# A change to a kernel

A Trainium2 kernel in raw Bass. Each change is traced through the code before it is run; then its result is given, and at the end why.

## The inputs

The reference program's inputs, by name, type and shape:

~~~text
x: float32 [8, 128, 512]
itok_B_2_6: int32 [8]
itok_Bx16_0_63: int32 [8, 16]
itok_B_207_1644: int32 [8]
condB_codebook: float32 [8]
itok_B_3_7: int32 [8]
L0_cond_W_gate: float32 [1376, 512]
L0_cond_W_up: float32 [1376, 512]
L0_cond_W_down: float32 [512, 1376]
L0_cond_A_gate: float32 [1, 16, 16, 512]
L0_cond_B_gate: float32 [1, 16, 1376, 16]
L0_cond_A_up: float32 [1, 16, 16, 512]
L0_cond_B_up: float32 [1, 16, 1376, 16]
L0_cond_A_down: float32 [1, 16, 16, 1376]
L0_cond_B_down: float32 [1, 16, 512, 16]
L1_cond_Wq: float32 [4096, 512]
L1_cond_Wk: float32 [1024, 512]
L1_cond_Wv: float32 [1024, 512]
L1_cond_Wo: float32 [512, 4096]
L1_cond_q_norm_w: float32 [128]
L1_cond_k_norm_w: float32 [128]
L1_cond_k_cache: float32 [64, 32, 8, 128]
L1_cond_v_cache: float32 [64, 32, 8, 128]
L2_cond_weight: float32 [512, 512]
L2_cond_scale_log: float32 [512, 4, 1]
L2_cond_lora_A: float32 [64, 512]
L2_cond_lora_B: float32 [512, 64]
L3_cond_weight: float32 [8, 512, 512]
~~~

## The kernel

This version passes the check below. Parts that the changes do not touch are left out, as marked.

~~~python
from contextlib import ExitStack
import numpy as np
import concourse.bass as bass
from concourse import mybir
F32 = mybir.dt.float32
F32R = mybir.dt.float32r
BF16 = mybir.dt.bfloat16
I32 = mybir.dt.int32
ALU = mybir.AluOpType
ACT = mybir.ActivationFunctionType
AX_X = mybir.AxisListType.X
P = 128
B, T, HID = 8, 128, 512
C = HID // P
F = 1376
FC = 11
FTAIL = F - (FC - 1) * P
RANK = 16
HALF = 4
HT = HALF * T
FP = FC * P
CH = FC + 1
D, HQ, HK = 128, 32, 8
REP = HQ // HK
NPP, PSIZE = 16, 32
# ... lines 26 to 30 left out
QW = REP * D
# ... lines 32 to 37 stand in the diff
SCALE = 1.0 / float(np.sqrt(D))
# ... lines 39 to 46 left out
LOWEST = -3.0e38
class Unit:
    def __init__(self, turn, k):
        self.turn, self.k = turn, k
# ... lines 51 to 83 left out
def cond_resid_kernel(nc, ins, out):
    ctx = ExitStack()
    with ctx:
        def dram(name, shape):
            return nc.dram_tensor(name, shape, F32, kind="Internal").ap()
        def sem(name):
            return ctx.enter_context(nc.semaphore(name))
        def keep(name, shape, dt=F32):
            return ctx.enter_context(nc.sbuf_tensor(name, shape, dt))
# ... lines 93 to 98 stand in the diff
        ring1 = ctx.enter_context(nc.psum_tensor("ring1", [P, 512], F32))
        o_ps = ctx.enter_context(nc.psum_tensor("o_ps", [P, 512], F32))
# ... lines 101 to 109 stand in the diff
        mask = keep("mask", [P, B, KEYS], BF16)
        ident = keep("ident", [P, P])
        half_neg = keep("half_neg", [P, 8])
        idx = keep("idx", [1, B * NPP + 2 * B], I32)
        l0 = ExitStack()
        def l0_sb(name, shape, dt=F32):
            return l0.enter_context(nc.sbuf_tensor(name, shape, dt))
        xT_h = l0_sb("xT_h", [P, C, HT], F32R)
        xT_l = l0_sb("xT_l", [P, C, HT], F32R)
        w_raw = l0_sb("w_raw", [P, 2, 2 * C * P])
# ... lines 120 to 125 stand in the diff
        lad_h = l0_sb("lad_h", [P, 2, P], F32R)
        lad_l = l0_sb("lad_l", [P, 2, P], F32R)
        blk = l0_sb("blk", [P, 2 * HT], BF16)
        tb_h = l0_sb("tb_h", [P, 3, HT], F32R)
        tb_l = l0_sb("tb_l", [P, 3, HT], F32R)
        e_sb = l0_sb("e_sb", [P, 2, HT])
        wd_raw = l0_sb("wd_raw", [P, 3, HID])
# ... lines 133 to 147 stand in the diff
        def l1_sb(name, shape, dt=F32):
            return l1.enter_context(nc.sbuf_tensor(name, shape, dt))
# ... lines 150 to 156 left out
        xh = l1_sb("xh", [P, B, C, T], F32R)
        xl = l1_sb("xl", [P, B, C, T], F32R)
# ... lines 159 to 182 left out
        bias = l1_sb("bias", [P, 8])
# ... lines 184 to 187 left out
        def l2_sb(name, shape, dt=F32):
            return l2.enter_context(nc.sbuf_tensor(name, shape, dt))
# ... lines 190 to 196 left out
        w2_h = l2_sb("w2_h", [P, C, HID], F32R)
        w2_l = l2_sb("w2_l", [P, C, HID], F32R)
# ... lines 199 to 206 stand in the diff
        score max_begun topped biased exped inverted normed_v normed_s pt pth ptl pv
        vh_set vl_set vnh_set vnl_set oh ol y y_added
        w2_hi w2_lo w3_hi w3_lo x2T_done x2T_hi x2T_lo l2_done x3_added x3T_done x3T_hi x3T_lo l3_done x4_added stored""".split()
        S = {n: sem(n) for n in names}
        w_in = [sem(f"w_in_{n}") for n in range(2)]
        wd_in = [sem(f"wd_in_{n}") for n in range(3)]
        x_in = [sem(f"x_in_{n}") for n in range(2)]
        k_page_in = [sem(f"k_page_in_{b}") for b in range(B)]
# ... lines 215 to 235 left out
        def _(sp):
            def load(dst, src, s):
                sp.dma_start(dst, src).then_inc(s, 16)
# ... lines 239 to 261 left out
            def load_wd(q):
                hf, n = divmod(q, CH)
                r = wd_block(q)
                if r >= 3:
                    before = r - 3
                    sp.wait_ge(S["wd_lo"], before // FC * CH + before % FC + 1)
                if n == FC - 1:
                    sp.wait_ge(S["wd_zero"], hf + 1)
# ... lines 270 to 281 stand in the diff
            load_w(3)
            sp.wait_ge(S["xl_set"], C)
            load(xT_raw, ins["xT"][:, :, HT:], S["xT_in"])
            load(x_sb[:, 0:HALF, :], ins["x"][0:HALF].rearrange("b t n -> t b n"), x_in[0])
            for b in range(B):
                load(lbd[b * RANK:(b + 1) * RANK, :],
# ... lines 288 to 306 stand in the diff
            def load_k(u):
                if u.turn is None and u.k < B or u.turn is not None:
                    sp.wait_ge(k_page_in[u.seq], NPP * 16)
# ... lines 310 to 322 left out
            def load_wo(u, h):
                sp.dma_start(stage[:, h % 2, 0:HID],
                             ins["WoT"][bass.ds(u.head, 1), :, h, :].rearrange("a p n -> (a p) n")
# ... lines 326 to 333 stand in the diff
                    load_wqkv(first, 1)
                    load_k(first)
# ... lines 336 to 340 left out
                if n == 6:
                    for h in (0, 1):
                        sp.wait_ge(S["wqkv_l"], h + 3)
                        load_wo(first, h)
                if n == 8:
# ... lines 346 to 352 stand in the diff
                        sp.wait_ge(S["wqkv_l"], u.heads(C, h + 3))
                    else:
                        sp.wait_ge(S["wo_l"], u.heads(REP, h - 1))
# ... lines 356 to 384 left out
            for b in range(B):
                sp.wait_ge(S["x4_added"], b + 1)
                load(out[b, :, :], x_sb[:, b, :], S["stored"])
# ... lines 388 to 393 stand in the diff
            pool.dma_start(nw[:, 1, :], ins["kw"].partition_broadcast(P)).then_inc(S["nw_in"], 16)
            pool.iota(pos_i[:, :], pattern=[[0, B]], base=0, channel_multiplier=1).then_inc(S["iota_set"], 1)
            pool.iota(key_i[:, :], pattern=[[1, L]], base=0, channel_multiplier=0).then_inc(S["iota_set"], 1)
# ... lines 397 to 424 left out
            def copy_values(first, last):
                for n in range(first, last):
                    b, j = divmod(n, NPP)
                    pg = pool.value_load(idx[0:1, n:n + 1], min_val=0, max_val=63)
                    pool.dma_start(v_pages[b, j * PSIZE:(j + 1) * PSIZE, :, :].rearrange("s h d -> s (h d)"),
# ... lines 430 to 445 stand in the diff
                pool.wait_ge(S["vh_set"], u.count(1, 1))
                pool.tensor_tensor(vl[:, u.k % 2, :, :], v_raw[:, :, :], vh[:, u.k % 2, :, :].bitcast(F32), ALU.subtract
# ... lines 448 to 486 left out
        def _(act_e):
            def sines():
# ... lines 489 to 507 stand in the diff
                if n == 0:
# ... lines 509 to 527 left out
            def high_t(hf, k):
                act_e.wait_ge(S["t_masked"], 3 * hf + k + 1)
# ... lines 530 to 537 stand in the diff
                if n >= 2:
                    act_e.wait_ge(S["lad_used"], n - 1)
                act_e.activation(lad_h[:, n % 2, :].rearrange("p (b r) -> p b r", b=B), lad[:, :, n % FC, :], ACT.Copy
                                 ).then_inc(S["lad_hi"], 1)
# ... lines 542 to 553 left out
            def split_wqkv(u, c):
                if c == 0 and u.back(1):
                    act_e.wait_ge(S["kv_done"], u.count(1, 0))
                act_e.wait_ge(stage_in[c % 2], staged(u, "in", c))
                act_e.activation(wh[:, c, :], stage[:, c % 2, :], ACT.Copy).then_inc(S["wqkv_h"], 1)
            def split_wo(u, h):
                if h == 0 and u.back(1):
# ... lines 561 to 566 stand in the diff
                n = B * NPP + b
                a = act_e.value_load(idx[0:1, n:n + 1], min_val=0, max_val=15)
# ... lines 569 to 627 stand in the diff
            def new_wo(u, h):
# ... lines 629 to 724 left out
            def step(u):
# ... lines 726 to 735 left out
                normalise(u + -2, 1)
# ... lines 737 to 742 stand in the diff
                copy_k(u)
# ... lines 744 to 751 left out
# ... lines 752 to 758 stand in the diff
# ... lines 759 to 785 left out
        def _(pe):
            mm = nc.tensor.matmul
            pe.wait_ge(S["ident_set"], 2)
            def delta(g):
                if g:
                    pe.wait_ge(S["delta_copied"], g)
                else:
                    pe.wait_ge(S["l2_in"], 32)
                mm(ring[1][:, :], l2a[:, g * P:(g + 1) * P], l2b[:, :], start=True, stop=True).then_inc(S["delta"], 1)
            def three(out, parts, start, stop):
                k, last = 0, 3 * len(parts) - 1
                for (a_h, a_l), (b_h, b_l) in parts:
                    for a, b in ((a_h, b_h), (a_h, b_l), (a_l, b_h)):
# ... lines 799 to 840 stand in the diff
                q = hf * CH + k
                pe.wait_ge(S["wd_hi"], q + 1)
# ... lines 843 to 853 stand in the diff
                    if k == FC:
# ... lines 855 to 883 stand in the diff
                    pe.wait_ge(S["x1l"], b + 1)
                    pe.wait_ge(S["x1h"], b + 1)
# ... lines 886 to 894 left out
            def project_q(u):
# ... lines 896 to 899 left out
                elif u.k >= 1:
# ... lines 901 to 908 stand in the diff
                pe.wait_ge(S["q_copied"], u.count(1, 1))
                project(u, QW, 2 * D, "kv_done")
            def scores(u, h):
# ... lines 912 to 915 left out
                if h == 0:
                    for name in ("qh", "ql", "kch", "kcl", "knh", "knl"):
# ... lines 918 to 923 stand in the diff
# ... lines 924 to 977 left out
            def transpose_keys(u):
# ... lines 979 to 981 left out
# ... lines 982 to 988 stand in the diff
                    i = nc.tensor.transpose(ring[1][:, c * P:(c + 1) * P], k_raw[:, c, :], ident[:, :])
# ... lines 990 to 1064 left out
        def _(dve):
            v = nc.vector
            chain = [0]
            def then(ins):
                chain[0] += 1
                ins.then_inc(S["step_done"], 1)
                dve.wait_ge(S["step_done"], chain[0])
# ... lines 1072 to 1083 left out
            def reduce_angles(n):
# ... lines 1085 to 1090 left out
                then(v.scalar_tensor_tensor(red, turns, -PI_B, red, ALU.mult, ALU.add))
# ... lines 1092 to 1102 stand in the diff
                if n == 0:
# ... lines 1104 to 1118 left out
            def mask_t(hf, k):
                if k < 2:
# ... lines 1121 to 1131 stand in the diff
                dve.wait_ge(S["wd_hi"], q + 1)
                v.tensor_tensor(wd_l[:, q % 2, :], wd_source(q), wd_h[:, q % 2, :].bitcast(F32), ALU.subtract
                                ).then_inc(S["wd_lo"], 1)
# ... lines 1135 to 1148 stand in the diff
                dve.wait_ge(S["key_copied"], 1)
                then(v.tensor_scalar(nw[:, 0, :], nw[:, 0, :], SCALE, None, ALU.mult))
                v.memset(mask[:, :, L:KEYS], 0.0)
                for b in range(B):
                    i = v.tensor_scalar(mask[:, b, 0:L], key, lens[:, b:b + 1], NEG, ALU.is_ge, ALU.mult)
                i.then_inc(S["mask_ready"], 1)
# ... lines 1155 to 1162 left out
                    v.tensor_tensor(rope_tab[:, 2 * n, :, 64:128], cos, wide(n, 1), ALU.mult).then_inc(S["rope_ready"], 1)
# ... lines 1164 to 1167 left out
            def codebook():
                dve.wait_ge(S["code_in"], 16)
                then(v.tensor_reduce(cmax, code, AX_X, ALU.max, apply_absolute_value=True))
                then(v.tensor_scalar(cmax, cmax, 1e-8, None, ALU.max))
                then(v.reciprocal(cmax, cmax))
                then(v.tensor_scalar(code, code, cmax, None, ALU.mult))
# ... lines 1174 to 1190 stand in the diff
                        then(v.tensor_scalar(tmp, norm, t, code[:, 2 * n:2 * n + 1], ALU.is_le, ALU.mult))
# ... lines 1192 to 1196 left out
                elif part == 4:
# ... lines 1198 to 1204 stand in the diff
                                ).then_inc(S["act_lo"], 1)
                dve.wait_ge(S["lad_hi"], n + 1)
                v.tensor_tensor(lad_l[:, n % 2, :].rearrange("p (b r) -> p b r", b=B), lad[:, :, n % FC, :],
                                lad_h[:, n % 2, :].rearrange("p (b r) -> p b r", b=B).bitcast(F32), ALU.subtract
                                ).then_inc(S["lad_lo"], 1)
            def split_wqkv(u, c):
                dve.wait_ge(S["wqkv_h"], u.heads(C, c + 1))
                v.tensor_tensor(wl[:, c, :], stage[:, c % 2, :], wh[:, c, :].bitcast(F32), ALU.subtract
                                ).then_inc(S["wqkv_l"], 1)
            def split_wo(u, h):
# ... lines 1215 to 1271 stand in the diff
            def new_wo(u, h):
# ... lines 1273 to 1400 left out
            def step(u):
# ... lines 1402 to 1409 left out
                mask_max(u + -1, 1)
# ... lines 1411 to 1416 stand in the diff
                low_new_v(u)
# ... lines 1418 to 1480 left out
    def lora_in(a):
        return blocks(a[0].transpose(0, 2, 1))
# ... lines 1483 to 1519 left out
    ins = {k[3:]: nc.dram_tensor(k, a.shape, _mybir.dt.from_np(a.dtype), kind="ExternalInput").ap()
           for k, a in arrays.items()}
# ... lines 1522 to 1525 left out
~~~

## The check

Each version is built for the chip and then run in the instruction-level simulator with its race detector on. The run must end, and the outputs must be finite and agree with the reference within bounds. A version can fail by a data race, a semaphore race, a deadlock, NaN or inf, wrong values, a read of memory that it has not written, or a refusal by the build. The simulator fills memory that was never written with NaN and refuses most reads of bytes that still belong to an earlier tile. The race detector takes semaphore waits and drains, with what follows from them, as order. Queue order serves between TensorE's matmuls and transposes, except in the row-tile case below; on another engine it does not order a compute instruction's write after an earlier compute instruction's read, whatever the distance. It also counts as data races, when nothing orders them, two engines on one PSUM bank and 32-partition quadrant, reads included; two matmuls from different row tiles of one tiling mode into one bank and quadrant; and two Pool instructions in which different Q7 cores both read or both write the same 16 partitions, the cores being counted from each operand's start partition. A wait on an engine's compute instruction covers its earlier compute instructions. Most reads of SBUF or PSUM bytes last written under another tensor's name are refused, padding included.

## Change 1, to the kernel above

~~~diff
--- before.py
+++ after.py
@@ -32,6 +32,7 @@
 QKV = QW + 2 * D
 DEPTH = 4
 UNITS = HK * B
+SP_PAGES = 84
 LORA2 = 64
 NCODE = 8
 EPS = 1e-06
@@ -93,6 +94,7 @@
         k_pages = dram("k_pages", (B, L, HK, D))
         v_pages = dram("v_pages", (B, L, HK, D))
         w2_dram = dram("w2_dram", (P, C, HID))
+        scale_dram = dram("scale_dram", (2, C, HID))
         sc0 = ctx.enter_context(nc.psum_tensor("sc0", [P, 2, 512], F32))
         sc1 = ctx.enter_context(nc.psum_tensor("sc1", [P, 2, 512], F32))
         ring0 = ctx.enter_context(nc.psum_tensor("ring0", [P, 512], F32))
@@ -101,9 +103,10 @@
         proj_ps = ctx.enter_context(nc.psum_tensor("proj_ps", [P, 512], F32))
         score_ps = [sc0, sc1]
         ring = [ring0, ring1]
-        gate_ps = [sc0[:, 0, :], sc0[:, 1, :]]
-        up_ps = [sc1[:, 0, :], sc1[:, 1, :]]
-        seq_ps = [o_ps[:, :], proj_ps[:, :], sc0[:, 0, :], sc1[:, 0, :]]
+        gate_ps, up_ps = o_ps[:, :], proj_ps[:, :]
+        lad_ps = ring0[:, :]
+        seq_ps = [sc0[:, 0, :], sc0[:, 1, :], sc1[:, 0, :], sc1[:, 1, :]]
+        turn_ps = [ring1[:, :], o_ps[:, :], ring1[:, :], o_ps[:, :]] + seq_ps
         down_ps = [o_ps[:, :], proj_ps[:, :]]
         x_sb = keep("x_sb", [P, B, HID])
         rope_tab = keep("rope_tab", [P, 4, B, D])
@@ -120,6 +123,9 @@
         w_h = l0_sb("w_h", [P, 2, 2, C + 1, P], F32R)
         w_l = l0_sb("w_l", [P, 2, 2, C + 1, P], F32R)
         lb = l0_sb("lb", [P, 2, FP])
+        prep = l0_sb("prep", [P, 9, HID])
+        l2a = l0_sb("l2a", [LORA2, HID])
+        l2b = l0_sb("l2b", [LORA2, HID])
         act_h = l0_sb("act_h", [P, FC, HT], F32R)
         act_l = l0_sb("act_l", [P, FC, HT], F32R)
         lad = l0_sb("lad", [P, B, FC, RANK])
@@ -133,15 +139,13 @@
         lbd = l0_sb("lbd", [P, HID])
         wd_h = l0_sb("wd_h", [P, 2, HID], F32R)
         wd_l = l0_sb("wd_l", [P, 2, HID], F32R)
-        prep = l0_sb("prep", [P, 9, HID])
-        l2a = l0_sb("l2a", [LORA2, HID])
-        l2b = l0_sb("l2b", [LORA2, HID])
         small = l0_sb("small", [P, 40])
+        scales = l0_sb("scales", [P, 2, C * HID // P])
         len_i = l0_sb("len_i", [P, B], I32)
         pos_i = l0_sb("pos_i", [P, B], I32)
         nw = l0_sb("nw", [P, 3, D])
         key_i = e_sb[:, 1, :].bitcast(I32)
-        tb_raw = e_sb[:, 0, :]
+        tb_raw = prep[:, 8, :]
         xT_raw = x_sb[:, HALF:, :]
         l0.close()
         l1 = ExitStack()
@@ -199,8 +203,8 @@
         w3_l = l2_sb("w3_l", [P, 2, C, HID], F32R)
         l2.close()
         names = """idx_in xT_in lad_in lb_in lbd_in zero_set w_zero wd_zero xh_set xl_set w_hi w_lo wd_hi wd_lo wd_used lad_hi lad_lo t_masked t_hi t_lo act_f act_hi act_lo key_copied l2_in code_in nw_in len_in
-        ident_set iota_set blk_set const_set w2_put w2_in w2_ready delta delta_copied scale_exp w2_loaded
-        t_done gate_up exp_g ln_g sigmoid gated lad_used down x1_added
+        ident_set iota_set blk_set const_set w2_put w2_in w2_ready delta delta_copied sl_in scale_exp scale_inv scale_put w2_loaded
+        t_done gate_up silu lad_used down x1_added
         step_done ang_ready sin_ready rope_ready mask_ready x1T x1h x1l wqkv_h wqkv_l wo_h wo_l
         q_done kv_done q_copied k_copied q_sq k_sq q_ss k_ss q_var k_var q_pow k_pow
         qcos qsin qrope kcos ksin ksum krope kcT qT knT kch qh knh kcl ql knl
@@ -270,12 +274,31 @@
                 load(wd_raw[0:rows(n), r % 3, :], ins["WdT"][n * P:n * P + rows(n), :], wd_in[r % 3])
             copied = [0]
             def copy_keys(many):
-                for n in range(copied[0], min(copied[0] + many, B * NPP)):
+                for n in range(copied[0], min(copied[0] + many, SP_PAGES)):
                     b, j = divmod(n, NPP)
                     pg = sp.value_load(idx[0:1, n:n + 1], min_val=0, max_val=63)
                     load(k_pages[b, j * PSIZE:(j + 1) * PSIZE, :, :].rearrange("s h d -> s (h d)"),
                          ins["k_cache"][bass.ds(pg, 1), :, :, :].rearrange("a s h d -> (a s) (h d)"), k_page_in[b])
                 copied[0] += many
+            def load_group(g):
+                if g == 0:
+                    sp.wait_ge(S["scale_exp"], 1)
+                    sp.dma_start(scale_dram[0].rearrange("g (a n) -> (g a) n", n=C * HID // P), scales[:, 0, :]
+                                 ).then_inc(S["scale_put"], 16)
+                    sp.wait_ge(S["scale_inv"], 1)
+                    sp.dma_start(scale_dram[1].rearrange("g (a n) -> (g a) n", n=C * HID // P), scales[:, 1, :]
+                                 ).then_inc(S["scale_put"], 16)
+                    sp.wait_ge(S["rope_ready"], 4)
+                    sp.wait_ge(S["mask_ready"], 1)
+                    sp.wait_ge(S["scale_put"], 32)
+                else:
+                    sp.wait_ge(S["w2_ready"], g)
+                load(prep[:, 0, :], ins["W2T"][:, g, :], S["w2_in"])
+                load(prep[:, 1, :], scale_dram[0, g, :].partition_broadcast(P), S["w2_in"])
+                load(prep[:, 2, :], scale_dram[1, g, :].partition_broadcast(P), S["w2_in"])
+            def store_group(g):
+                sp.wait_ge(S["w2_ready"], g + 1)
+                sp.dma_start(w2_dram[:, g, :], prep[:, 4, :]).then_inc(S["w2_put"], 16)
             load_w(0)
             load_w(1)
             load_w(2)
@@ -288,19 +311,32 @@
                      ins["BdT"][bass.ds(adapter(b), 1), :, :].rearrange("a r f -> (a r) f"), S["lbd_in"])
             for q in range(4, CH):
                 load_w(q)
-                copy_keys(5)
+                if q == 5:
+                    load_group(0)
+                copy_keys(3)
+                if q == CH - 1:
+                    store_group(0)
+                    load_group(1)
             for n in range(3):
                 load_wd(n)
             load_w(CH)
             load_w(CH + 1)
-            for n in range(3, FC):
-                load_wd(n)
-                copy_keys(1)
+            load_wd(3)
+            copy_keys(3)
             sp.wait_ge(S["xl_set"], 2 * C)
             load(x_sb[:, HALF:, :], ins["x"][HALF:].rearrange("b t n -> t b n"), x_in[1])
             for q in range(CH + 2, 2 * CH):
                 load_w(q)
-                copy_keys(5)
+                n = q - CH + 2
+                load_wd(n if n < FC else n - FC + CH)
+                copy_keys(4)
+                if q == CH + 4:
+                    store_group(1)
+                    load_group(2)
+                if q == CH + 8:
+                    store_group(2)
+                    load_group(3)
+            store_group(3)
             def of_head(pages, u):
                 v = pages[u.seq, :, :, :].rearrange("(c p) h d -> p c (h d)", p=P)
                 return v[:, :, bass.ds(u.head * D, D)]
@@ -326,8 +362,9 @@
                              ).then_inc(stage_in[h % 2], 16)
             first = Unit(None, 0)
             for n in range(FC):
-                load_wd(CH + n)
-                copy_keys(1)
+                if n >= 3:
+                    load_wd(CH + n)
+                copy_keys(2)
                 if n == 2:
                     sp.wait_ge(S["gate_up"], 4 * FC)
                     load_wqkv(first, 0)
@@ -346,7 +383,6 @@
                     for h in (2, 3):
                         sp.wait_ge(S["wo_l"], h - 1)
                         load_wo(first, h)
-            copy_keys(B * NPP)
             def load_out(u, h):
                 if u.new_head():
                     if h < 2:
@@ -388,6 +424,7 @@
             sp.wait_ge(S["stored"], 16 * B)
         @block.gpsimd
         def _(pool):
+            pool.dma_start(scales[:, 0, :], ins["slT"].rearrange("g (a n) -> (g a) n", n=C * HID // P)).then_inc(S["sl_in"], 16)
             pool.dma_start(len_i[:, :], ins["lens"].partition_broadcast(P)).then_inc(S["len_in"], 16)
             pool.dma_start(nw[:, 2, 0:D // 2], ins["inv_freq"].partition_broadcast(P)).then_inc(S["nw_in"], 16)
             pool.dma_start(nw[:, 0, :], ins["qw"].partition_broadcast(P)).then_inc(S["nw_in"], 16)
@@ -430,16 +467,13 @@
                                    ins["v_cache"][bass.ds(pg, 1), :, :, :].rearrange("a s h d -> (a s) (h d)")
                                    ).then_inc(v_page_in[b], 16)
             pool.wait_ge(S["idx_in"], 48)
-            pool.wait_ge(S["rope_ready"], 4)
-            pool.wait_ge(S["mask_ready"], 1)
-            for g in range(C):
-                if g:
-                    pool.wait_ge(S["w2_put"], 16 * g)
-                pool.dma_start(prep[:, 0, :], ins["W2T"][:, g, :]).then_inc(S["w2_in"], 16)
-                pool.dma_start(prep[:, 1, :], ins["slT"][g, :].partition_broadcast(P)).then_inc(S["w2_in"], 16)
-                copy_values(g * 2 * NPP, (g + 1) * 2 * NPP)
-                pool.wait_ge(S["w2_ready"], g + 1)
-                pool.dma_start(w2_dram[:, g, :], prep[:, 0, :]).then_inc(S["w2_put"], 16)
+            copy_values(0, B * NPP)
+            for n in range(SP_PAGES, B * NPP):
+                b, j = divmod(n, NPP)
+                pg = pool.value_load(idx[0:1, n:n + 1], min_val=0, max_val=63)
+                pool.dma_start(k_pages[b, j * PSIZE:(j + 1) * PSIZE, :, :].rearrange("s h d -> s (h d)"),
+                               ins["k_cache"][bass.ds(pg, 1), :, :, :].rearrange("a s h d -> (a s) (h d)")
+                               ).then_inc(k_page_in[b], 16)
             def split_v(u):
                 if not u.exists():
                     return
@@ -489,19 +523,16 @@
                 act_e.wait_ge(S["ang_ready"], 2)
                 for n in range(2):
                     act_e.activation(prep[:, 4 + n, :], prep[:, 2 + n, :], ACT.Sin).then_inc(S["sin_ready"], 1)
-            def group_scale(g):
+            def copy_delta(g):
                 act_e.wait_ge(S["delta"], g + 1)
                 if g:
                     act_e.wait_ge(S["w2_ready"], g)
-                act_e.activation(prep[:, 2, :], ring[1][:, :], ACT.Copy).then_inc(S["delta_copied"], 1)
-                act_e.wait_ge(S["w2_in"], 32 * (g + 1))
-                act_e.activation(prep[:, 1, :], prep[:, 1, :], ACT.Exp).then_inc(S["scale_exp"], 1)
-            def split_x(hf):
+                act_e.activation(prep[:, 3, :], ring[1][:, :], ACT.Copy, scale=0.5).then_inc(S["delta_copied"], 1)
+            def high_x(hf, c):
                 act_e.wait_ge(S["xT_in"], 16 * (hf + 1))
                 if hf:
                     act_e.wait_ge(S["gate_up"], 2 * FC)
-                for c in range(C):
-                    act_e.activation(xT_h[:, c, :], xT_raw[:, c, :], ACT.Copy).then_inc(S["xh_set"], 1)
+                act_e.activation(xT_h[:, c, :], xT_raw[:, c, :], ACT.Copy).then_inc(S["xh_set"], 1)
             def split_w(q):
                 hf, n = divmod(q, CH)
                 act_e.wait_ge(w_in[q % 2], w_count(q))
@@ -530,8 +561,6 @@
                 act_e.activation(tb_h[:, k, :], tb_raw, ACT.Copy).then_inc(S["t_hi"], 1)
             def high_act(n):
                 act_e.wait_ge(S["act_f"], n + 1)
-                if n == FC:
-                    act_e.wait_ge(S["down"], HALF)
                 act_e.activation(act_h[:, n % FC, :], e_sb[:, n % 2, :], ACT.Copy).then_inc(S["act_hi"], 1)
                 if n == 0:
                     act_e.wait_ge(S["lad_in"], 2 * B * 16)
@@ -561,6 +590,19 @@
                     act_e.wait_ge(S["y"], u.count(1, 0))
                 act_e.wait_ge(stage_in[h % 2], staged(u, "out", h))
                 act_e.activation(woh[:, h, :], stage[:, h % 2, 0:HID], ACT.Copy).then_inc(S["wo_h"], 1)
+            def silu(n):
+                act_e.wait_ge(S["gate_up"], 2 * n + 1)
+                if n >= 2:
+                    act_e.wait_ge(S["act_lo"], n - 1)
+                if n == 1:
+                    act_e.wait_ge(S["key_copied"], 1)
+                act_e.activation(e_sb[:, n % 2, :], gate_ps, ACT.Silu).then_inc(S["silu"], 1)
+            def high_x1(b):
+                act_e.wait_ge(S["x1T"], b + 1)
+                act_e.activation(xh[:, b, :, :], turn_ps[b].rearrange("p (c t) -> p c t", c=C),
+                                 ACT.Copy).then_inc(S["x1h"], 1)
+            act_e.wait_ge(S["sl_in"], 16)
+            act_e.activation(scales[:, 0, :], scales[:, 0, :], ACT.Exp).then_inc(S["scale_exp"], 1)
             act_e.wait_ge(S["idx_in"], 48)
             act_e.wait_ge(S["zero_set"], 1)
             for b in range(B):
@@ -569,59 +611,58 @@
                 act_e.dma_start(lb[b * RANK:(b + 1) * RANK, :, 0:F],
                                 ins["BguT"][bass.ds(a, 1), :, :, :].rearrange("a r k f -> (a r) k f")).then_inc(S["lb_in"], 16)
                 if b == 3:
-                    split_x(0)
+                    for c in range(C):
+                        high_x(0, c)
             split_w(0)
             split_w(1)
             high_t(0, 0)
             high_t(0, 1)
             sines()
-            for hf in range(2):
-                for m in range(FC):
-                    n = hf * FC + m
-                    if m < FC - 1:
-                        split_w(hf * CH + m + 2)
-                    act_e.wait_ge(S["gate_up"], 2 * n + 1)
-                    if n >= 2:
-                        act_e.wait_ge(S["act_lo"], n - 1)
-                    if m == 0:
-                        act_e.wait_ge(S["t_lo"], 3 * hf + 2)
-                    if n == 1:
-                        act_e.wait_ge(S["key_copied"], 1)
-                    e = e_sb[:, n % 2, :]
-                    act_e.activation(e, gate_ps[n % 2], ACT.Exp, scale=-1.0).then_inc(S["exp_g"], 1)
-                    if m:
-                        high_act(n - 1)
-                    act_e.wait_ge(S["exp_g"], n + 1)
-                    act_e.activation(e, e, ACT.Ln, bias=1.0).then_inc(S["ln_g"], 1)
-                    act_e.wait_ge(S["ln_g"], n + 1)
-                    act_e.activation(e, e, ACT.Exp, scale=-1.0).then_inc(S["sigmoid"], 1)
-                    if m == 3:
-                        group_scale(2 * hf)
-                high_act(hf * FC + FC - 1)
-                split_wd(hf * CH)
-                split_wd(hf * CH + 1)
-                high_t(hf, 2)
-                for k in range(2, CH):
-                    split_wd(hf * CH + k)
-                    if k == 2:
-                        group_scale(2 * hf + 1)
-                    if hf and k in (3, 5):
-                        split_wqkv(Unit(None, 0), k - 3)
-                        split_wqkv(Unit(None, 0), k - 2)
-                    if hf and k in (7, 9):
-                        split_wo(Unit(None, 0), k - 7)
-                        split_wo(Unit(None, 0), k - 6)
-                    if hf == 0 and k == 3:
-                        split_w(CH)
-                        split_x(1)
-                    if hf == 0 and k == 7:
-                        split_w(CH + 1)
-                        high_t(1, 0)
-                        high_t(1, 1)
-            for b in range(B):
-                act_e.wait_ge(S["x1T"], b + 1)
-                act_e.activation(xh[:, b, :, :], ring[b % 2][:, :].rearrange("p (c t) -> p c t", c=C),
-                                 ACT.Copy).then_inc(S["x1h"], 1)
+            split_w(2)
+            silu(0)
+            for n in range(1, FC):
+                high_act(n - 1)
+                if n == 4 or n == 9:
+                    copy_delta(n // 9)
+                split_w(n + 2)
+                if n >= FC - 3:
+                    split_wd(n - (FC - 3))
+                silu(n)
+            high_x(1, 0)
+            high_act(FC - 1)
+            high_x(1, 1)
+            high_x(1, 2)
+            high_x(1, 3)
+            split_w(CH + 1)
+            high_t(0, 2)
+            high_t(1, 0)
+            high_t(1, 1)
+            split_w(CH + 2)
+            split_wd(3)
+            silu(FC)
+            for m in range(1, FC):
+                high_act(FC + m - 1)
+                if m == 2 or m == 6:
+                    copy_delta(2 + m // 6)
+                if m < FC - 1:
+                    split_w(CH + m + 2)
+                split_wd(m + 3)
+                silu(FC + m)
+            high_act(2 * FC - 1)
+            act_e.wait_ge(S["w2_put"], 16 * C)
+            first = Unit(None, 0)
+            for k in range(2, CH):
+                split_wd(CH + k)
+                if k == 2:
+                    high_t(1, 2)
+                if k in (3, 5):
+                    split_wqkv(first, k - 3)
+                    split_wqkv(first, k - 2)
+                if k in (7, 9):
+                    split_wo(first, k - 7)
+                    split_wo(first, k - 6)
+                if k in (4, 6, 8, 10):
+                    high_x1(k // 2 - 2)
             def new_wqkv(u, c):
                 if u.new_head():
                     split_wqkv(u, c)
@@ -737,6 +778,9 @@
                 normalise(u + -2, 2)
                 new_wo(u + -2, 1)
                 copy_q(u)
+                if u.turn is None and u.k == 0:
+                    for b in range(HALF, B):
+                        high_x1(b)
                 high_pt(u + -2, 0)
                 high_pt(u + -2, 1)
                 exp(u + -1, 0)
@@ -752,7 +796,6 @@
                 new_wqkv(u + 1, 1)
                 high_cached_k(u)
                 new_wo(u + -2, 3)
-            act_e.wait_ge(S["w2_put"], 16 * C)
             run_steps(act_e, step)
             def high_w3(b):
                 act_e.wait_ge(w3_load[b % 2], 16 * (b // 2 + 1))
@@ -799,42 +842,58 @@
                         i = mm(out, a, b, start=start and k == 0, stop=stop and k == last)
                         k += 1
                 return i
-            def lora_in(hf):
+            def lora_in(hf, k):
                 q = hf * CH
-                pe.wait_ge(S["w_hi"], q + 1)
-                pe.wait_ge(S["w_lo"], q + 1)
-                pe.wait_ge(S["xh_set"], C * (hf + 1))
-                pe.wait_ge(S["xl_set"], C * (hf + 1))
-                for k in range(2):
-                    if hf and k == 0:
-                        pe.wait_ge(S["t_masked"], 3)
-                    if hf and k == 1:
-                        pe.wait_ge(S["delta_copied"], 2)
-                    three(ring[k][:, :], [((w_h[:, q % 2, k, c, :], w_l[:, q % 2, k, c, :]), (xT_h[:, c, :], xT_l[:, c, :]))
-                                          for c in range(C)], True, True).then_inc(S["t_done"], 1)
-            def gate_up(n):
+                if k == 0:
+                    pe.wait_ge(S["w_hi"], q + 1)
+                    pe.wait_ge(S["w_lo"], q + 1)
+                if hf and k == 1:
+                    pe.wait_ge(S["t_masked"], 4)
+                if hf and k == 0:
+                    pe.wait_ge(S["delta_copied"], 2)
+                bank = ring[1][:, :] if hf else seq_ps[k]
+                for c in range(C):
+                    if k == 0:
+                        pe.wait_ge(S["xh_set"], C * hf + c + 1)
+                        pe.wait_ge(S["xl_set"], C * hf + c + 1)
+                    i = three(bank, [((w_h[:, q % 2, k, c, :], w_l[:, q % 2, k, c, :]), (xT_h[:, c, :], xT_l[:, c, :]))],
+                              c == 0, c == C - 1)
+                i.then_inc(S["t_done"], 1)
+            def gate_base(n):
                 hf, m = divmod(n, FC)
                 q = hf * CH + m + 1
                 pe.wait_ge(S["w_hi"], q + 1)
                 pe.wait_ge(S["w_lo"], q + 1)
-                for k, bank in enumerate((gate_ps, up_ps)):
-                    if n >= 2:
-                        pe.wait_ge(S["act_f"], n - 1)
-                    if n == FC + 1:
-                        pe.wait_ge(S["x1_added"], HALF)
-                    three(bank[n % 2], [((w_h[:, q % 2, k, c, :], w_l[:, q % 2, k, c, :]), (xT_h[:, c, :], xT_l[:, c, :]))
-                                        for c in range(C)], True, False)
-                    if m == 0:
-                        pe.wait_ge(S["t_lo"], 3 * hf + k + 1)
-                    three(bank[n % 2], [((w_h[:, q % 2, k, C, :], w_l[:, q % 2, k, C, :]), (tb_h[:, k, :], tb_l[:, k, :]))],
-                          False, True).then_inc(S["gate_up"], 1)
+                if n:
+                    pe.wait_ge(S["silu"], n)
+                three(gate_ps, [((w_h[:, q % 2, 0, c, :], w_l[:, q % 2, 0, c, :]), (xT_h[:, c, :], xT_l[:, c, :]))
+                                for c in range(C)], True, False)
+            def up_base(n):
+                hf, m = divmod(n, FC)
+                q = hf * CH + m + 1
+                if n:
+                    pe.wait_ge(S["act_f"], n)
+                three(up_ps, [((w_h[:, q % 2, 1, c, :], w_l[:, q % 2, 1, c, :]), (xT_h[:, c, :], xT_l[:, c, :]))
+                              for c in range(C)], True, False)
+            def lora_out(n, k):
+                hf, m = divmod(n, FC)
+                q = hf * CH + m + 1
+                if m == 0:
+                    pe.wait_ge(S["t_lo"], 3 * hf + k + 1)
+                three((gate_ps, up_ps)[k], [((w_h[:, q % 2, k, C, :], w_l[:, q % 2, k, C, :]), (tb_h[:, k, :], tb_l[:, k, :]))],
+                      False, True).then_inc(S["gate_up"], 1)
+            def gate_up(n):
+                gate_base(n)
+                lora_out(n, 0)
+                up_base(n)
+                lora_out(n, 1)
             def lora_down(n):
                 hf, m = divmod(n, FC)
                 pe.wait_ge(S["act_lo"], n + 1)
                 pe.wait_ge(S["lad_lo"], n + 1)
-                if m == 0:
-                    pe.wait_ge(S["t_lo"], 3 * hf + 1)
-                i = three(ring[0][:, :], [((lad_h[:, n % 2, :], lad_l[:, n % 2, :]), (act_h[:, m, :], act_l[:, m, :]))],
+                if m == 0 and hf:
+                    pe.wait_ge(S["t_masked"], 3)
+                i = three(lad_ps, [((lad_h[:, n % 2, :], lad_l[:, n % 2, :]), (act_h[:, m, :], act_l[:, m, :]))],
                           m == 0, m == FC - 1)
                 i.then_inc(S["lad_used"], 1)
             def down(hf, k):
@@ -843,11 +902,11 @@
                 pe.wait_ge(S["wd_lo"], q + 1)
                 if k == FC:
                     pe.wait_ge(S["t_lo"], 3 * hf + 3)
-                if k == 0:
-                    pe.wait_ge(S["act_f"], (hf + 1) * FC)
-                if k == 0 and hf:
-                    pe.wait_ge(S["x1_added"], HALF)
+                if k < FC:
+                    pe.wait_ge(S["act_lo"], hf * FC + k + 1)
                 for j in range(HALF):
+                    if k == 0 and hf:
+                        pe.wait_ge(S["x1_added"], j + 1)
                     ts = slice(j * T, (j + 1) * T)
                     a = (act_h[:, k, ts], act_l[:, k, ts]) if k < FC else (tb_h[:, 2, ts], tb_l[:, 2, ts])
                     i = three(seq_ps[j], [(a, (wd_h[:, q % 2, :], wd_l[:, q % 2, :]))], k == 0, k == FC)
@@ -855,29 +914,47 @@
                         i.then_inc(S["down"], 1)
                     elif j == HALF - 1:
                         i.then_inc(S["wd_used"], 1)
-            lora_in(0)
-            for hf in range(2):
-                for m in range(FC):
-                    n = hf * FC + m
-                    gate_up(n)
-                    if m >= 2:
-                        lora_down(n - 2)
-                    if m == 1:
-                        delta(2 * hf)
-                lora_down(hf * FC + FC - 2)
-                lora_down(hf * FC + FC - 1)
-                delta(2 * hf + 1)
-                for k in range(CH):
-                    down(hf, k)
-                    if hf == 0 and k == 7:
-                        lora_in(1)
-            for b in range(B):
+            def turn_x1(b):
                 pe.wait_ge(S["x1_added"], b + 1)
-                if b >= 2:
-                    pe.wait_ge(S["x1l"], b - 1)
+                if b < HALF:
+                    pe.wait_ge(S["act_f"], 2 * FC)
+                    pe.wait_ge(S["delta_copied"], C)
+                    if b >= 2:
+                        pe.wait_ge(S["x1l"], b - 1)
                 for c in range(C):
-                    i = nc.tensor.transpose(ring[b % 2][:, c * P:(c + 1) * P], x_sb[:, b, c * P:(c + 1) * P], ident[:, :])
+                    i = nc.tensor.transpose(turn_ps[b][:, c * P:(c + 1) * P], x_sb[:, b, c * P:(c + 1) * P], ident[:, :])
                 i.then_inc(S["x1T"], 1)
+            lora_in(0, 0)
+            lora_in(0, 1)
+            for n in range(FC):
+                gate_up(n)
+                if n >= 1:
+                    lora_down(n - 1)
+                if n == 1 or n == 8:
+                    delta(n // 8)
+            down(0, 0)
+            lora_down(FC - 1)
+            down(0, 1)
+            lora_in(1, 0)
+            gate_base(FC)
+            lora_in(1, 1)
+            down(0, 2)
+            up_base(FC)
+            lora_out(FC, 0)
+            lora_out(FC, 1)
+            for m in range(1, FC):
+                gate_up(FC + m)
+                lora_down(FC + m - 1)
+                if m + 2 < CH:
+                    down(0, m + 2)
+                if m == 1 or m == 5:
+                    delta(2 + m // 5)
+            for k in range(CH):
+                down(1, k)
+                if k == 0:
+                    lora_down(2 * FC - 1)
+                if k in (4, 6, 8, 10):
+                    turn_x1(k // 2 - 2)
             def project(u, cols, width, name):
                 b = u.seq
                 if cols == 0 and u.turn is None and u.k < B:
@@ -901,8 +978,11 @@
                     pe.wait_ge(S["k_copied"], u.count(1, 0))
                     pe.wait_ge(S["vnl_set"], u.count(1, 0))
                 else:
-                    pe.wait_ge(S["x1_added"], B)
+                    pe.wait_ge(S["act_f"], 2 * FC)
                 project(u, 0, QW, "q_done")
+                if u.turn is None and u.k == 0:
+                    for b in range(HALF, B):
+                        turn_x1(b)
             def project_kv(u):
                 if not u.exists():
                     return
@@ -918,6 +998,8 @@
                         pe.wait_ge(S[name], u.count(1, 1))
                 if h >= 2 or u.back(1):
                     pe.wait_ge(S["topped"], u.count(REP, h - 1))
+                else:
+                    pe.wait_ge(S["x1l"], B)
                 for s in range(2):
                     ks = slice(s * SPLIT, (s + 1) * SPLIT)
                     for k, (a, w) in enumerate(((qTh, kTh), (qTh, kTl), (qTl, kTh))):
@@ -982,7 +1064,7 @@
                 if u.back(2):
                     pe.wait_ge(S["ptl"], (u + -2).count(KC, 4))
                 elif u.k == 0:
-                    pe.wait_ge(S["x1l"], B)
+                    pe.wait_ge(S["x1l"], HALF)
                 else:
                     pe.wait_ge(S["knl"], u.count(1, 0))
                 for c in range(LC):
@@ -1092,11 +1174,10 @@
                 then(v.scalar_tensor_tensor(red, turns, -PI_C, red, ALU.mult, ALU.add))
                 then(v.tensor_scalar(red, red, quarter * TWO_PI, PI_IN, ALU.add, ALU.min))
                 v.tensor_scalar(red, red, -PI_IN, None, ALU.max).then_inc(S["ang_ready"], 1)
-            def split_x(hf):
-                for c in range(C):
-                    dve.wait_ge(S["xh_set"], C * hf + c + 1)
-                    v.tensor_tensor(xT_l[:, c, :], xT_raw[:, c, :], xT_h[:, c, :].bitcast(F32), ALU.subtract
-                                    ).then_inc(S["xl_set"], 1)
+            def low_x(hf, c):
+                dve.wait_ge(S["xh_set"], C * hf + c + 1)
+                v.tensor_tensor(xT_l[:, c, :], xT_raw[:, c, :], xT_h[:, c, :].bitcast(F32), ALU.subtract
+                                ).then_inc(S["xl_set"], 1)
             def split_w(q):
                 hf, n = divmod(q, CH)
                 dve.wait_ge(S["w_hi"], q + 1)
@@ -1121,11 +1202,11 @@
                     dve.wait_ge(S["t_done"], 2 * hf + k + 1)
                 else:
                     dve.wait_ge(S["lad_used"], (hf + 1) * FC)
-                    dve.wait_ge(S["act_hi"], (hf + 1) * FC)
-                if k == 1:
-                    dve.wait_ge(S["t_lo"], 3 * hf + 1)
-                v.tensor_tensor(tb_raw, ring[k % 2][:, :], blk[:, hf * HT:(hf + 1) * HT], ALU.mult
-                                ).then_inc(S["t_masked"], 1)
+                if 3 * hf + k:
+                    dve.wait_ge(S["t_lo"], 3 * hf + k)
+                src = lad_ps if k == 2 else ring[1][:, :] if hf else seq_ps[k]
+                v.tensor_tensor(tb_raw, src, blk[:, hf * HT:(hf + 1) * HT], ALU.mult).then_inc(S["t_masked"], 1)
+            def low_t(hf, k):
                 dve.wait_ge(S["t_hi"], 3 * hf + k + 1)
                 v.tensor_tensor(tb_l[:, k, :], tb_raw, tb_h[:, k, :].bitcast(F32), ALU.subtract).then_inc(S["t_lo"], 1)
             def split_wd(q):
@@ -1135,14 +1216,19 @@
                 if q % CH == FC - 4:
                     dve.wait_ge(S["wd_lo"], q + 1)
                     v.memset(wd_raw[FTAIL:, wd_block(q) % 3, :], 0.0).then_inc(S["wd_zero"], 1)
-            split_x(0)
+            dve.wait_ge(S["scale_exp"], 1)
+            v.reciprocal(scales[:, 1, :], scales[:, 0, :]).then_inc(S["scale_inv"], 1)
+            for c in range(C):
+                low_x(0, c)
             split_w(0)
             reduce_angles(0)
             reduce_angles(1)
             split_w(1)
             dve.wait_ge(S["blk_set"], 3)
             mask_t(0, 0)
+            low_t(0, 0)
             mask_t(0, 1)
+            low_t(0, 1)
             key = prep[:, 6, :]
             v.tensor_copy(key, key_i).then_inc(S["key_copied"], 1)
             def masks():
@@ -1174,17 +1260,17 @@
                 then(v.tensor_tensor(thr, small[:, 0:NCODE - 1], small[:, 1:NCODE], ALU.add))
                 then(v.tensor_scalar(thr, thr, 0.5, None, ALU.mult))
             def weight2(g, part):
-                w, scale, delta, tmp, norm = (prep[:, n, :] for n in range(5))
-                leaf = [prep[:, 5 + n, :] for n in range(4)]
+                w, scale, norm, delta = (prep[:, n, :] for n in range(4))
+                tmp = w
+                leaf = [prep[:, 4 + n, :] for n in range(4)]
                 if part == 0:
                     dve.wait_ge(S["delta_copied"], g + 1)
-                    dve.wait_ge(S["scale_exp"], g + 1)
-                    then(v.tensor_scalar(delta, delta, 0.5, None, ALU.mult))
+                    dve.wait_ge(S["w2_in"], 48 * (g + 1))
                     then(v.tensor_tensor(w, w, delta, ALU.add))
-                    then(v.reciprocal(tmp, scale))
-                elif part == 1:
-                    then(v.tensor_tensor(norm, w, tmp, ALU.mult))
-                if part == 1 or part == 2:
+                    then(v.tensor_tensor(norm, w, norm, ALU.mult))
+                elif part == 1 or part == 2:
+                    if g:
+                        dve.wait_ge(S["w2_put"], 16 * g)
                     for n in (2 * part - 2, 2 * part - 1):
                         t = thr[:, 2 * n:2 * n + 1]
                         v.tensor_scalar(leaf[n], norm, t, code[:, 2 * n + 1:2 * n + 2], ALU.is_gt, ALU.mult)
@@ -1198,7 +1284,7 @@
                     then(v.tensor_tensor(tmp, leaf[0], norm, ALU.subtract))
                     then(v.tensor_tensor(tmp, tmp, norm, ALU.add))
                     then(v.tensor_tensor(tmp, tmp, scale, ALU.mult))
-                    v.tensor_tensor(w, tmp, delta, ALU.add).then_inc(S["w2_ready"], 1)
+                    v.tensor_tensor(leaf[0], tmp, delta, ALU.add).then_inc(S["w2_ready"], 1)
             def low_act(n):
                 dve.wait_ge(S["act_hi"], n + 1)
                 v.tensor_tensor(act_l[:, n % FC, :], e_sb[:, n % 2, :], act_h[:, n % FC, :].bitcast(F32), ALU.subtract
@@ -1215,57 +1301,90 @@
                 dve.wait_ge(S["wo_h"], u.heads(REP, h + 1))
                 v.tensor_tensor(wol[:, h, :], stage[:, h % 2, 0:HID], woh[:, h, :].bitcast(F32), ALU.subtract
                                 ).then_inc(S["wo_l"], 1)
-            for hf in range(2):
-                for m in range(FC):
-                    n = hf * FC + m
-                    if m < FC - 1:
-                        split_w(hf * CH + m + 2)
-                    if m:
-                        low_act(n - 1)
-                    e = e_sb[:, n % 2, :]
-                    dve.wait_ge(S["sigmoid"], n + 1)
-                    v.tensor_tensor(e, gate_ps[n % 2], e, ALU.mult).then_inc(S["gated"], 1)
-                    dve.wait_ge(S["gated"], n + 1)
-                    dve.wait_ge(S["gate_up"], 2 * n + 2)
-                    v.tensor_tensor(e, up_ps[n % 2], e, ALU.mult).then_inc(S["act_f"], 1)
-                    if n == 0:
-                        masks()
-                    elif n == 1:
-                        rotary_tables()
-                    elif n == 2:
-                        codebook()
-                    if 4 <= m < 9:
-                        weight2(2 * hf, m - 4)
-                low_act(hf * FC + FC - 1)
-                split_wd(hf * CH)
-                split_wd(hf * CH + 1)
-                mask_t(hf, 2)
-                for k in range(2, CH):
-                    split_wd(hf * CH + k)
-                    if hf and k in (3, 5):
-                        split_wqkv(Unit(None, 0), k - 3)
-                        split_wqkv(Unit(None, 0), k - 2)
-                    if hf and k in (7, 9):
-                        split_wo(Unit(None, 0), k - 7)
-                        split_wo(Unit(None, 0), k - 6)
-                    if k % 2 == 0 and k < 11:
-                        weight2(2 * hf + 1, k // 2 - 1)
-                    if hf == 0 and k == 3:
-                        split_w(CH)
-                        split_x(1)
-                    if hf == 0 and k == 7:
-                        split_w(CH + 1)
-                        mask_t(1, 0)
-                        mask_t(1, 1)
-                dve.wait_ge(x_in[hf], 16)
-                for j in range(HALF):
-                    b = hf * HALF + j
-                    dve.wait_ge(S["down"], b + 1)
-                    v.tensor_tensor(x_sb[:, b, :], x_sb[:, b, :], seq_ps[j], ALU.add).then_inc(S["x1_added"], 1)
-            for b in range(B):
+            def gated(n):
+                e = e_sb[:, n % 2, :]
+                dve.wait_ge(S["silu"], n + 1)
+                dve.wait_ge(S["gate_up"], 2 * n + 2)
+                v.tensor_tensor(e, up_ps, e, ALU.mult).then_inc(S["act_f"], 1)
+            def add_x1(b):
+                if b % HALF == 0:
+                    dve.wait_ge(x_in[b // HALF], 16)
+                dve.wait_ge(S["down"], b + 1)
+                v.tensor_tensor(x_sb[:, b, :], x_sb[:, b, :], seq_ps[b % HALF], ALU.add).then_inc(S["x1_added"], 1)
+            def low_x1(b):
                 dve.wait_ge(S["x1h"], b + 1)
-                v.tensor_tensor(xl[:, b, :, :], ring[b % 2][:, :].rearrange("p (c t) -> p c t", c=C),
+                v.tensor_tensor(xl[:, b, :, :], turn_ps[b].rearrange("p (c t) -> p c t", c=C),
                                 xh[:, b, :, :].bitcast(F32), ALU.subtract).then_inc(S["x1l"], 1)
+            split_w(2)
+            gated(0)
+            for n in range(1, FC):
+                low_act(n - 1)
+                split_w(n + 2)
+                if n >= FC - 3:
+                    split_wd(n - (FC - 3))
+                if n == 1:
+                    masks()
+                elif n == 2:
+                    rotary_tables()
+                elif n == 3:
+                    codebook()
+                else:
+                    weight2(*divmod(n - 4, 5))
+                gated(n)
+            low_x(1, 0)
+            low_act(FC - 1)
+            low_x(1, 1)
+            low_x(1, 2)
+            low_x(1, 3)
+            mask_t(0, 2)
+            split_w(CH + 1)
+            low_t(0, 2)
+            mask_t(1, 0)
+            low_t(1, 0)
+            weight2(1, 2)
+            mask_t(1, 1)
+            low_t(1, 1)
+            split_w(CH + 2)
+            split_wd(3)
+            gated(FC)
+            for m in range(1, FC):
+                low_act(FC + m - 1)
+                if m < FC - 1:
+                    split_w(CH + m + 2)
+                split_wd(m + 3)
+                if m == 1:
+                    weight2(1, 3)
+                    weight2(1, 4)
+                elif m == 2:
+                    weight2(2, 0)
+                elif m == 3:
+                    weight2(2, 1)
+                    weight2(2, 2)
+                elif m < 6:
+                    weight2(2, m - 1)
+                else:
+                    weight2(3, m - 6)
+                if m == FC - 1:
+                    for b in range(HALF):
+                        add_x1(b)
+                gated(FC + m)
+            low_act(2 * FC - 1)
+            first = Unit(None, 0)
+            for k in range(2, CH):
+                split_wd(CH + k)
+                if k == 2:
+                    mask_t(1, 2)
+                    low_t(1, 2)
+                if k in (3, 5):
+                    split_wqkv(first, k - 3)
+                    split_wqkv(first, k - 2)
+                if k in (7, 9):
+                    split_wo(first, k - 7)
+                    split_wo(first, k - 6)
+                if k in (4, 6, 8, 10):
+                    low_x1(k // 2 - 2)
+            for b in range(HALF, B):
+                add_x1(b)
             def new_wqkv(u, c):
                 if u.new_head():
                     split_wqkv(u, c)
@@ -1411,6 +1530,9 @@
                 low_pt(u + -2, 0)
                 low_pt(u + -2, 1)
                 cos_q(u)
+                if u.turn is None and u.k == 0:
+                    for b in range(HALF, B):
+                        low_x1(b)
                 cos_k(u)
                 low_pt(u + -2, 2)
                 invert(u + -1, 0)
~~~

### Trace

1. Hunks in order.
- Constants: `SP_PAGES = 84`. DRAM: `scale_dram`.
- PSUM: `gate_ps`/`up_ps` become o_ps/proj_ps, `lad_ps` is ring0, `seq_ps` is the four sc banks, and `turn_ps` is new.
- SBUF: `prep`, `l2a`, `l2b` move; `scales` (128 B per partition) is added; `tb_raw` becomes `prep[:, 8, :]`.
- Semaphores: `sl_in`, `scale_inv`, `scale_put`, `silu` are added; `exp_g`, `ln_g`, `sigmoid`, `gated` go.
- SP: `load_group`/`store_group` are added; the order of `load_w`, `load_wd`, `copy_keys` changes.
- Pool: loads `scales`, copies all value pages and key pages 84 to 127; its W2 loop goes.
- ACT: `copy_delta`, `high_x`, `silu`, `high_x1` and a new main order.
- PE: `lora_in(hf, k)`, a split gate/up, `turn_x1`, `down` interleaved with the second half.
- DVE: `low_x`, `low_t`, a shorter `weight2`, `gated`, `add_x1`, `low_x1` and a new main order.

2. Does every key page get copied? SP: 8 trips of 3 = 24, then 3 more = 27, 10 trips of 4 = 67, 11 trips of 2 = 89, clipped by `min(copied[0] + many, SP_PAGES)` to 84. Pool takes `range(SP_PAGES, B * NPP)`, 84 to 127. Each page is copied once, and each `k_page_in[b]` gets 16 increments of 16, which `load_k` waits for.

3. Does every down-weight block get loaded once? `load_wd(0..2)`, `load_wd(3)`, then q = 14 to 23 gives n = 4 to 13: blocks 4 to 10, then `n - FC + CH` = 12, 13, 14. The last loop gives 15 to 22. Blocks 11 and 23 are the adapter rows (`k == FC`), loaded apart. The set is complete.

4. Early part, `scales`. Pool's DMA raises `sl_in` to 16; ACT waits 16, takes Exp in place, raises `scale_exp`; DVE waits 1 and writes `scales[:, 1, :]` with `reciprocal`. SP waits for each before its store, and for `scale_put` 32 before reading `scale_dram`. Writers precede readers, all with completion waits.

5. `tb_raw` in `prep[:, 8, :]`: could a mask write overtake a reader? `mask_t` waits for `t_lo` 3*hf + k, so the previous `low_t` has finished; that `low_t` waited for `t_hi`, ACT's read. The counts run (0,0)=1, (0,1)=2, (0,2)=3, (1,0)=4, and the DVE order issues them that way. `leaf` now uses only slots 4 to 7, so `weight2` does not meet slot 8.

6. PSUM, first trips. `gate_base(n)` waits for `silu` n before rewriting o_ps; `up_base(n)` waits for `act_f` n before rewriting proj_ps. For n = 0 neither bank has an earlier user among the printed lines. `lora_in(0, k)` uses sc0 banks 0 and 1; `mask_t(0, k)` reads them; `down(0, 0)` rewrites them only after `act_lo` 1, which follows both masks on DVE. No bank conflict appears here.

7. `prep[:, 3, :]` held an angle that ACT's Sin reads. `copy_delta(0)` rewrites it at n = 4, after `high_act(3)` waited for `act_f` 4. DVE's `gated(3)` comes after `rotary_tables` at n = 2, the consumer of the sines, so the old use is over.

8. SP's first blocking point: at q = 5, `load_group(0)` waits for `rope_ready` 4 and `mask_ready` 1. By then `load_w(0..5)` are issued. DVE produces the two at n = 1 and n = 2, needing `split_w` up to block 4. No cycle. SP then runs q = 6 to 11; `split_w(10)` at n = 8 is fed by `load_w(10)`.

9. SP's second blocking point, q = 11: `load_w(11)`, `copy_keys(3)`, then `store_group(0)`, whose first line is `sp.wait_ge(S["w2_ready"], g + 1)`, that is 1. `for n in range(3): load_wd(n)` stands after the q loop, so no down-weight load has been issued while SP waits here.

10. Who raises `w2_ready` to 1? Only `weight2(g, 4)`: `v.tensor_tensor(leaf[0], tmp, delta, ALU.add).then_inc(S["w2_ready"], 1)`. DVE calls `weight2(*divmod(n - 4, 5))`: n = 4 gives (0, 0), n = 7 gives (0, 3), n = 8 gives (0, 4). So part 4 of group 0 is in trip n = 8.

11. What stands before it in trip n = 8 on DVE? `low_act(7)`, `split_w(10)`, then `if n >= FC - 3: split_wd(n - (FC - 3))`. With FC = 11 the bound is 8, so `split_wd(0)` runs, ahead of `weight2(0, 4)`. It begins with `dve.wait_ge(S["wd_hi"], q + 1)`, value 1.

12. Who raises `wd_hi`? ACT's `split_wd(0)`, also in its trip n = 8, after `split_w(10)`. Its body is not printed, but it splits `wd_raw` block 0, whose arrival `wd_in[0]` signals; `load_wd(0)` is the only printed producer. That DMA sits behind SP's `store_group(0)`. The cycle is: SP waits for `w2_ready` 1, DVE for `wd_hi` 1 before it can reach part 4, ACT for `wd_in[0]`, and `wd_in[0]` needs SP. Each engine issues its own stream in order, as the Trainium skill's overview states: own program counter, joined only by semaphores.

13. Can some other line break the cycle? `load_wd` is called only on SP, first at that later loop; the printed SP lines before it call only `load_w`, `load`, `copy_keys` and the group functions. The old order issued no group waits on SP at all: Pool did that work, so the loads flowed freely. Nothing raises `w2_ready` elsewhere. PE cannot help: it increments neither semaphore.

14. The remaining places, briefly. `delta(1)` at n = 8, `delta(2)` and `delta(3)` at m = 1 and 5 match `copy_delta` at n = 9, m = 2 and 6; `ring[1]` between them is covered by `t_masked` 4, and by `lora_out(FC, 1)` waiting for `t_lo` 5. `turn_ps` uses the sc banks for b = 4 to 7 after their `x1_added`, and `scores` waits for `x1l` B. Those points lie past the stall.

15. Weighing: the printed order fixes a circular wait at n = 8, independent of timing. No earlier race, unwritten read or illegal operand was found in the first eight trips. The forecast is a deadlock, with SP at `store_group(0)`, DVE at `split_wd(0)` and ACT at its matching split. Unprinted in this circle is ACT's `split_wd` body, its wait on `wd_in[0]` included.

Verdict before the run: it deadlocks (chance of passing: 4 in 100).

### Result

The version deadlocked.

~~~text
DeadlockException: Deadlock detected!
simulate(): machine quiescent with 48 timeline(s) still parked — deadlock:
  core 0 I-11203: parked on SemWait { wait: SyncWait { sync_type: semaphore, id: 112, ant_name: Some("wd_hi"), wait_mode: sem_ge_imm, wait_value: Some(1), wait_reg: None }, receive_overhead_ns: 7 }
  core 0 I-4650: parked on SemWait { wait: SyncWait { sync_type: semaphore, id: 162, ant_name: Some("q_copied"), wait_mode: sem_ge_imm, wait_value: Some(1), wait_reg: None }, receive_overhead_ns: 35 }
  core 0 I-5244: parked on SemWait { wait: SyncWait { sync_type: semaphore, id: 225, ant_name: Some("wd_in_0"), wait_mode: sem_ge_imm, wait_value: Some(16), wait_reg: None }, receive_overhead_ns: 8 }
  core 0 I-653: parked on SemWait { wait: SyncWait { sync_type: semaphore, id: 134, ant_name: Some("w2_ready"), wait_mode: sem_ge_imm, wait_value: Some(1), wait_reg: None }, receive_overhead_ns: 0 }
[cut]
~~~

## Trying a fix

Steps 9 to 13 found this circle: `w2_ready` 1 is SP in `store_group(0)`, `wd_hi` 1 is DVE in `split_wd(0)`, `wd_in_0` 16 is ACT. The `q_copied` line only follows; the message is cut. A repair must issue the first three down-weight loads before that store.

~~~diff
--- before.py
+++ after.py
@@ -316,8 +316,8 @@
                 copy_keys(3)
                 if q == CH - 1:
+                    for n in range(3):
+                        load_wd(n)
                     store_group(0)
                     load_group(1)
-            for n in range(3):
-                load_wd(n)
             load_w(CH)
             load_w(CH + 1)
~~~

Blocks 0 to 2 fill three fresh slots of `wd_raw`, so `load_wd` waits for nothing and ACT and DVE pass trip 8 to raise `w2_ready`. The later group stores at q = 16 and 20 follow loads their trips need; no further circle shows. Counts and space stay. The risk is a hidden race past the stall: the later buffers reuse the first layer's memory, and their offsets and some waits are left out. Chance of passing: 66 in 100.

The patched version stopped with an error in the simulator.

~~~text
RuntimeError: Attempt to update semaphore #235 k_page_in_5 but it's being used by a software dma
~~~

### A second try, on top of the first

The first fault is gone and one that it hid now shows. The message says that semaphore 235, `k_page_in_5`, is used by a software DMA when another update reaches it. Each sequence has `NPP` = 16 pages, so sequence 5 owns pages 80 to 95. `SP_PAGES = 84` cuts it: SP's `copy_keys` takes 80 to 83, Pool's loop takes 84 to 95, and both raise `k_page_in[5]`. SP generates descriptors in hardware and Pool in software, as the Trainium skill's DMA page states. Step 2 counted the increments but not their kinds. A repair must give each of these semaphores one kind of DMA. SP's trips before `load_k` reach 24 + 3 + 40 + 22 = 89, so the boundary 80 is covered, while 96 would leave pages uncopied. No other printed semaphore of the change mixes the two.

~~~diff
--- before.py
+++ after.py
@@ -33,5 +33,5 @@
 DEPTH = 4
 UNITS = HK * B
-SP_PAGES = 84
+SP_PAGES = 80
 LORA2 = 64
 NCODE = 8
~~~

Pages 0 to 79 raise `k_page_in[0]` to `[4]` from SP alone and 80 to 127 raise `[5]` to `[7]` from Pool alone; each still reaches 256. SP's page 80 fell in trip 6 of the last down-weight loop, past its `gate_up` wait for 44, so likely most of the first layer ran. What remains is a race or wrong value later, where reused memory and left-out waits decide. Chance of passing: 75 in 100.

The patched version passed the check.

The pass confirms the moved loads and the boundary of 80 together; the first patched run, which ended in the other error, had shown the circle gone, and the patched version was not run on a chip. The patch cures both faults and gives up no order, moving four key pages to Pool. "SP's trips before `load_k` reach 89" is false: `load_k(first)` stands in trip 2, at 73 pages copied, and needs only sequence 0's 16. "A repair must issue the first three down-weight loads before that store" asks too much: `w2_ready` 1 needs only `load_wd(0)`, since `split_wd(1)` and `split_wd(2)` stand in trips 9 and 10.

## Why change 1 failed

Two rules decide the case, the first from the code and the second from the second message. SP issues in program order and blocks at a wait, so a load placed behind a wait cannot feed the instruction that must satisfy it. And in this simulator a semaphore in use by a software DMA takes no update from SP's hardware DMA.

Before the change, Pool did the group waits, so SP's loads did not stand behind them, and SP alone copied the key pages.

A chip would hang in the circular wait too (not run): the Trainium skill's page on debugging hangs names unsatisfiable semaphore waits as a cause. What a chip would do with the shared `k_page_in_5` was not run; the second message is the simulator's refusal.

The trace in hindsight. Steps 9 to 12 decided the deadlock. Step 2 checked only how many increments each `k_page_in[b]` gets, not which kind of DMA sends them, and so passed over the second fault.

Step 14 is false in one place. It says "Those points lie past the stall", but `delta(1)` at n = 8 does not: it needs `delta_copied` 1, set at ACT's n = 4, and the `lora_down(7)` before it needs `act_lo` 8, set in DVE's trip n = 8 before `split_wd(0)`. Step 8 calls q = 5 "SP's first blocking point", but `sp.wait_ge(S["xl_set"], C)` stands before it, outside the circle.

Step 12 rested on ACT's unprinted `split_wd` body; the parked `wd_in_0` at 16 settles it. Step 7 rested on the mostly unprinted `rotary_tables`. The patched version leaves those lines as they are and passed the check.

To carry over. When a queue that issues loads gains waits on compute results, list for each new wait what its producer's engine must pass first, and check that every load needed there from that queue is issued before the wait. When DMAs are shared out between SP and Pool, check also that no semaphore in use by Pool's software DMAs is raised by a DMA from SP.
